# A change to a kernel

A Trainium2 kernel in raw Bass. Each change is traced through the code before it is run; then its result is given, and at the end why.

## The inputs

From the reference program:

~~~python
kernel_name = 'mk_sandwich_d1_jaxref_r4_da72ca'
_drawn_inputs = setup_inputs
def setup_inputs(seed: int=0):
    np.random.seed(seed)
    _w = jnp.asarray
    def _L0_attn_setup():
        import jax, jax.numpy as jnp
        import numpy as np
        DIM = 256
        DIM_HEAD = 64
        HEADS = DIM // DIM_HEAD
        B, N = (2, 512)
        LN_EPS = 1e-05
        RMS_EPS = 1e-08
        def _rmsnorm(x, gamma):
            d = x.shape[-1]
            norm = jnp.linalg.norm(x, axis=-1, keepdims=True) * d ** (-0.5)
            return x / jnp.maximum(norm, RMS_EPS) * gamma
        def _layernorm(x, gamma, beta):
            mu = jnp.mean(x, axis=-1, keepdims=True)
            var = jnp.var(x, axis=-1, keepdims=True)
            return (x - mu) * jax.lax.rsqrt(var + LN_EPS) * gamma + beta
        key = jax.random.key(seed)
        ks = jax.random.split(key, 8)
        s = DIM ** (-0.5)
        return {'x': jax.random.normal(ks[0], (B, N, DIM), dtype=jnp.float32), 'ln_gamma': jnp.ones((DIM,), jnp.float32), 'ln_beta': jnp.zeros((DIM,), jnp.float32), 'q_gamma': jnp.ones((DIM_HEAD,), jnp.float32), 'k_gamma': jnp.ones((DIM_HEAD,), jnp.float32), 'w_q': jax.random.normal(ks[1], (DIM, DIM), jnp.float32) * s, 'w_k': jax.random.normal(ks[2], (DIM, DIM), jnp.float32) * s, 'w_v': jax.random.normal(ks[3], (DIM, DIM), jnp.float32) * s, 'w_o': jax.random.normal(ks[4], (DIM, DIM), jnp.float32) * s, 'b_o': jnp.zeros((DIM,), jnp.float32)}
    _L0_attn_in = _L0_attn_setup()
    def _L0_ffn_setup():
        import jax, jax.numpy as jnp
        import numpy as np
        B, S, H, E = (2, 2048, 256, 8)
        SCALE = 0.5
        key = jax.random.key(seed)
        k1, k2 = jax.random.split(key)
        x = jax.random.normal(k1, (B, S, H), dtype=jnp.float32)
        gate_w = jax.random.normal(k2, (E, H), dtype=jnp.float32) * 0.02
        coeff = SCALE * (1.0 + 0.05 * jnp.arange(E, dtype=jnp.float32))
        expert_w = coeff[:, None, None] * jnp.eye(H, dtype=jnp.float32)
        return {'x': x, 'gate_w': gate_w, 'expert_w': expert_w}
    _L0_ffn_in = _L0_ffn_setup()
    _d = {'L0_attn_x': _L0_attn_in['x'], 'L0_attn_ln_gamma': _L0_attn_in['ln_gamma'], 'L0_attn_ln_beta': _L0_attn_in['ln_beta'], 'L0_attn_q_gamma': _L0_attn_in['q_gamma'], 'L0_attn_k_gamma': _L0_attn_in['k_gamma'], 'L0_attn_w_q': _L0_attn_in['w_q'], 'L0_attn_w_k': _L0_attn_in['w_k'], 'L0_attn_w_v': _L0_attn_in['w_v'], 'L0_attn_w_o': _L0_attn_in['w_o'], 'L0_attn_b_o': _L0_attn_in['b_o'], 'L0_ffn_gate_w': _L0_ffn_in['gate_w'], 'L0_ffn_expert_w': _L0_ffn_in['expert_w']}
    _x0 = _d['L0_attn_x']
    _d['L0_attn_x'] = jax.random.normal(jax.random.fold_in(jax.random.key(seed), 1), (2, 2048, 256), dtype=_x0.dtype)
    del _x0
    return _d
def setup_inputs(seed=0):
    import zlib
    import numpy as np
    out = dict(_drawn_inputs(seed))
    spreads = {'L0_attn_ln_gamma': (1.0, 0.2),
     'L0_attn_ln_beta': (0.0, 0.1),
     'L0_attn_q_gamma': (1.0, 0.2),
     'L0_attn_k_gamma': (1.0, 0.2),
     'L0_attn_b_o': (0.0, 0.1)}
    factors = {}
    for name, (base, spread) in spreads.items():
        noise = np.random.default_rng([zlib.crc32(name.encode()), seed]).standard_normal(out[name].shape)
        drawn = base * np.exp(spread * noise) if base else spread * noise
        out[name] = jnp.asarray(drawn.astype(out[name].dtype))
    for name, factor in factors.items():
        out[name] = (out[name] * factor).astype(out[name].dtype)
    return out
~~~

## The kernel

This version passes the check below. Parts that the changes do not touch are left out, as marked.

~~~python
import math
from contextlib import ExitStack
import concourse.bass as bass
from concourse import mybir
def build(nc, x, wqkvT, woT, weT, wgT, ln_gamma, ln_beta, q_gamma, k_gamma, b_o, out):
    f32, f32r, f16, u32 = mybir.dt.float32, mybir.dt.float32r, mybir.dt.float16, mybir.dt.uint32
    ALU, ACT, AX = mybir.AluOpType, mybir.ActivationFunctionType, mybir.AxisListType
    P = 128
    NB, N, D = x.shape
    DH = q_gamma.shape[0]
    H = D // DH
    KH = D // P
    NE = wgT.shape[1]
    NT = N // P
    TG = 4
    NG = NT // TG
    QB = 1024
    NQB = N // QB
    QT = QB // P
    BANK = 512
    STEPS = NQB * NT
    LAG = 4
    NEF, NEP = 4, 4
# ... lines 24 to 30 stand in the diff
    TOP = 10.5
    nc.disable_value_cache = True
    with ExitStack() as ctx:
        def sb(name, shape, dt):
            return ctx.enter_context(nc.sbuf_tensor(name, shape, dt))
        def sem(name):
            return ctx.enter_context(nc.semaphore(name))
        x_all = sb("x_all", [P, NT, D], f32)
        wqkv_h, wqkv_l = (sb(n, [P, KH, 3 * D], f32r) for n in ("wqkv_h", "wqkv_l"))
        wo_h, wo_l = (sb(n, [P, KH, D], f32r) for n in ("wo_h", "wo_l"))
        we_h, we_l = (sb(n, [P, KH, NE * D], f32r) for n in ("we_h", "we_l"))
        wg_h, wg_l = (sb(n, [P, KH, NE], f32r) for n in ("wg_h", "wg_l"))
# ... lines 43 to 45 left out
        attn = sb("attn", [P, H * NQB * QT, DH], f32)
# ... lines 47 to 50 left out
        y_h, y_l = (sb(n, [P, KH, TG * P], f32r) for n in ("y_h", "y_l"))
        n_h, n_l = (sb(n, [P, KH, TG * P], f32r) for n in ("n_h", "n_l"))
        e_f32 = e_f[:, :, :].rearrange("p s n -> p (s n)")
        y_f = e_f32[:, 0:KH * TG * P].rearrange("p (k n) -> p k n", k=KH)
        sq = [e_f32[:, (2 + i) * 2 * D:(3 + i) * 2 * D] for i in range(2)]
        e_l16 = e_l[:, :, :].rearrange("p s n -> p (s n)")
        qk_n = [e_l16[:, i * 4 * D:(i + 1) * 4 * D].bitcast(f32) for i in range(2)]
        e_h16 = e_h[:, :, :].rearrange("p s n -> p (s n)")
        xhat = e_h16[:, 0:2 * TG * D].bitcast(f32).rearrange("p (t d) -> p t d", d=D)
        qk_s = [a[:, 2048:2048 + 6 * H * DH].rearrange("p (h c) -> p h c", h=2 * H)
                for a in (e_h16, e_l16)]
        q_sq = e_h16[:, 3584:3584 + 2 * D].bitcast(f32)
# ... lines 63 to 71 stand in the diff
        gam, bet = (sb(n, [P, KH], f32) for n in ("gam", "bet"))
        gam_row, bet_row = (e_f32[:, i * D:(i + 1) * D] for i in range(2))
        bo_row = sb("bo_row", [P, D], f32)
        qg_row, kg_row = (sb(n, [P, DH], f32) for n in ("qg_row", "kg_row"))
        gq = sb("gq", [P, DH], f32)
# ... lines 77 to 79 left out
        mv = sb("mv", [P, TG, 2], f32)
        var, sd, rs = (sb(n, [P, TG], f32) for n in ("var", "sd", "rs"))
# ... lines 82 to 87 left out
        nbias = sb("nbias", [P, H], f32)
        rl = sb("rl", [P, H, NT], f32)
        gs = sb("gs", [P, TG, NE], f32)
        gm = sb("gm", [P, TG], f32)
        hot = sb("hot", [P, TG, NE], f32)
# ... lines 93 to 99 stand in the diff
        ps_S = [bank(0, 2), bank(2, 2)]
        ps_O = bank(4, 4).rearrange("p (b c) -> p b c", c=BANK)[:, :, 0:2 * VW].rearrange(
            "p b (q c) -> p b q c", c=VW)
        ps_T = bank(0, 2).rearrange("p (k c) -> p k c", k=KH)
        ps_QK = [bank(2), bank(3)]
        ps_V = [bank(4)[:, 0:D], bank(5)[:, 0:D]]
        ps_TQ = bank(6).bitcast(f16)[:, 0:H * P]
        ps_TK = bank(7).bitcast(f16)[:, 0:2 * H * P]
# ... lines 108 to 114 stand in the diff
        raw_wqkv = raw_q[:, 0:KH * 3 * D].rearrange("p (k n) -> p k n", k=KH)
        raw_wo = raw_q[:, KH * 3 * D:KH * 4 * D].rearrange("p (k n) -> p k n", k=KH)
        raw_wg = sb("raw_wg", [P, KH, NE], f32)
        CQ, CESC, CV, CIV = (c_[:, i:i + 1] for i in range(4))
        tmp = [c_[:, i:i + 1] for i in range(4, 16)]
        owned = {}
        def sems(owner, names, first=2):
            made = [sem("s_" + n) for n in names.split()]
            owned.setdefault(owner, []).extend((m, first) for m in made)
            return made
        def start_of(s):
            return next((first for group in owned.values() for m, first in group if m is s), 0)
        def wait(eng, s, value):
            eng.wait_ge(s, value + start_of(s))
        def start_up(eng, owner):
            for s, first in owned.get(owner, []):
# ... lines 131 to 149 stand in the diff
            ap = ap.unsqueeze(axis)
            shape = list(ap.shape)
            shape[axis] = n
            return ap.to_broadcast(shape)
        def groups(eng, body):
            body(0, first=True)
            with eng.Fori(1, NG - 1) as gi:
                body(gi)
            body(NG - 1, last=True)
        class Chain:
            def __init__(self, eng, s, per):
                self.eng, self.s, self.per = eng, s, per
            def begin(self, g, n=0):
                self.g, self.n = g, n
            def link(self, ins):
                ins.then_inc(self.s, 1)
# ... lines 166 to 174 left out
        def _(sp):
            sp.dma_start(x_all[:, 0:TG, :], x_d[:, 0:TG, :]).then_inc(s_x, 16)
            sp.dma_start(raw_wqkv, wqkvT.rearrange("(k p) n -> p k n", p=P)).then_inc(s_wq, 16)
            sp.dma_start(raw_wo, woT.rearrange("(k p) n -> p k n", p=P)).then_inc(s_wq, 16)
            with sp.Fori(1, NG) as gi:
                wait(sp, s_x, gi * 16)
                sp.dma_start(x_all[:, bass.ds(gi * TG, TG), :], x_d[:, bass.ds(gi * TG, TG), :]).then_inc(s_x, 16)
            def store(b, gi):
                g = b * NG + gi
                wait(sp, s_fin, g + 1)
                sp.dma_start(out_d[:, bass.ds(g * TG, TG), :], x_all[:, bass.ds(gi * TG, TG), :]).then_inc(s_out, 16)
            with sp.Fori(0, NB - 1) as b:
                with sp.Fori(0, NG) as gi:
# ... lines 188 to 191 left out
                    sp.dma_start(x_all[:, bass.ds(gi * TG, TG), :], x_d[:, bass.ds((g + NG) * TG, TG), :]).then_inc(s_x, 16)
# ... lines 193 to 196 left out
        def _(pool):
# ... lines 198 to 201 left out
            for e in range(NE):
                pool.memset(rank[:, e:e + 1], float(NE - e)).then_inc(s_rank, 1)
            for i in range(2 * H):
                pool.memset(rcol[:, i:i + 1], 1.0 if i < H else 1.0 / KSCALE).then_inc(s_rank, 1)
            pool.memset(v_mm[:, :, DH:DH + 1], 1.0).then_inc(s_ones, 1)
# ... lines 207 to 211 left out
            with pool.Fori(0, NB) as b:
                with pool.Fori(0, NG) as gi:
                    for t in range(TG):
# ... lines 215 to 218 left out
                        pool.tensor_tensor(qv, qv, spread(gq[:, :], 1, H), ALU.mult).then_inc(s_qg, 1)
                        wait(pool, s_qg, n + 1)
                        wait(pool, s_qs, n)
                        pool.tensor_tensor(q_sq[:, :], qn, qn, ALU.mult).then_inc(s_q2, 1)
                with pool.Fori(0, H * NQB) as u:
                    unit = b * H * NQB + u
# ... lines 225 to 272 stand in the diff
            start_up(act, "act")
            for col, src in ((gam, ln_gamma), (bet, ln_beta)):
                for k in range(KH):
                    act.dma_start(col[:, k:k + 1], src[k * P:(k + 1) * P].rearrange("(p o) -> p o", o=1)).then_inc(s_small, 16)
            for dst, src in ((gam_row, ln_gamma), (bet_row, ln_beta), (bo_row, b_o), (qg_row, q_gamma), (kg_row, k_gamma)):
                act.dma_start(dst[:, :], src.partition_broadcast(P)).then_inc(s_small, 16)
# ... lines 279 to 281 left out
            act.activation(wqkv_h[:, :, :], raw_wqkv, ACT.Copy).then_inc(s_wh, 1)
            act.activation(wo_h[:, :, :], raw_wo, ACT.Copy).then_inc(s_wh, 1)
            wait(act, s_small, 160)
            act.activation(wg_h[:, :, :], raw_wg[:, :, :], ACT.Copy).then_inc(s_wh, 1)
            act.activation(xhat[:, 0:KH, :], raw_wqkv[:, :, 2 * D:3 * D], ACT.Square, accum_out=part[:, 0:1]).then_inc(s_prepA, 1)
            act.activation(sq[0][:, 0:D], gam_row[:, :], ACT.Square, accum_out=part[:, 1:2]).then_inc(s_prepA, 1)
            act.activation(sq[0][:, D:2 * D], bet_row[:, :], ACT.Square, accum_out=part[:, 2:3]).then_inc(s_prepA, 1)
            wait(act, s_we, 16)
            act.activation(we_h[:, :, :], raw_we, ACT.Copy).then_inc(s_wh, 1)
            wait(act, s_prep, 6)
            act.activation(tmp[7], tmp[6], ACT.Sqrt).then_inc(s_prepA, 1)
            with act.Fori(0, NB) as b:
# ... lines 294 to 296 left out
                def affine(g, dst, done):
                    for k in range(KH):
                        act.activation(dst[:, k, :], ps_T[:, k, :], ACT.Identity, bias=bet[:, k:k + 1],
                                       scale=gam[:, k:k + 1]).then_inc(done, 1)
# ... lines 301 to 326 left out
                def a_act(gi, first=False, last=False):
                    g = b * NG + gi
                    for t in range(TG):
                        n, at = g * TG + t, gi * TG + t
# ... lines 331 to 351 left out
                act.activation(nm[:, 0:H], bank(0)[:, 0:H], ACT.Sqrt).then_inc(s_mx, 1)
                wait(act, s_nb, 2 * b + 2)
                def exp_step(hh, h, k):
                    s = hh * STEPS + k
                    wait(act, s_S, s + 1)
                    if not (isinstance(h, int) and k < NEF):
                        wait(act, s_El, s - NEF + 1)
                    act.activation(e_f[:, k % NEF, :], ps_S[k % 2], ACT.Exp, bias=bias_of(h), scale=CESC).then_inc(s_E, 1)
                    j = k - 1
                    if j in ACT_H:
                        if not (isinstance(h, int) and j < NEP):
                            wait(act, s_PV, s - NEP)
                        wait(act, s_E, s)
                        act.activation(e_h[:, j % NEP, :], e_f[:, j % NEF, :], ACT.Copy).then_inc(s_EhA, 1)
                def bias_of(h):
                    return nbias[:, h:h + 1] if isinstance(h, int) else nbias[:, bass.ds(h, 1)]
                def head_act(b, h):
                    hh = b * H + h
                    for k in range(STEPS):
                        exp_step(hh, h, k)
# ... lines 372 to 409 stand in the diff
            wait(dve, s_prepP, 1)
            wait(dve, s_prepA, 3)
            dve.tensor_scalar(tmp[4], part[:, 1:2], float(D), None, ALU.mult).then_inc(s_prep, 1)
            wait(dve, s_prep, 1)
            dve.tensor_tensor(tmp[5], tmp[4], part[:, 2:3], ALU.add).then_inc(s_prep, 1)
            wait(dve, s_prep, 2)
            dve.tensor_scalar(tmp[8], bank(0)[:, 0:1], 2.0, None, ALU.mult).then_inc(s_prep, 1)
            wait(dve, s_prep, 3)
            dve.tensor_tensor(tmp[9], tmp[5], tmp[8], ALU.mult).then_inc(s_prep, 1)
# ... lines 419 to 421 left out
            dve.tensor_scalar(tmp[6], tmp[10], 2.0 ** -28, None, ALU.mult).then_inc(s_prep, 1)
            wait(dve, s_small, 160)
            dve.tensor_tensor(gq[:, :], qg_row[:, :], kg_row[:, :], ALU.mult).then_inc(s_prep, 1)
            wait(dve, s_prep, 7)
            dve.tensor_reduce(tmp[0], gq[:, :], AX.X, ALU.max, apply_absolute_value=True).then_inc(s_prep, 1)
            wait(dve, s_prep, 8)
            dve.tensor_scalar(tmp[1], tmp[0], 1e-30, 1.0 / QMAX, ALU.max, ALU.mult).then_inc(s_prep, 1)
# ... lines 429 to 439 left out
            dve.tensor_scalar(CESC, tmp[3], 1.0 / (KSCALE * math.sqrt(DH)), None, ALU.mult).then_inc(s_prep, 1)
            wait(dve, s_prep, 16)
            dve.tensor_scalar(gq[:, :], gq[:, :], CQ, None, ALU.mult).then_inc(s_const, 1)
            for i, (w, hi, lo) in enumerate(((raw_wqkv, wqkv_h, wqkv_l), (raw_wo, wo_h, wo_l), (raw_wg[:, :, :], wg_h, wg_l), (raw_we, we_h, we_l))):
                wait(dve, s_wh, i + 1)
                dve.tensor_tensor(lo[:, :, :], w, hi[:, :, :].bitcast(f32), ALU.subtract).then_inc(s_ws, 1)
            ln_a = Chain(dve, s_dve, 2 * TG + 1)
            qk_a = Chain(dve, s_dq, 2)
            with dve.Fori(0, NB) as b:
# ... lines 449 to 504 left out
                def a_dve(gi, first=False, last=False):
                    g = b * NG + gi
                    for t in range(TG):
                        n, at = g * TG + t, gi * TG + t
# ... lines 509 to 536 left out
                dve.tensor_scalar(nbias[:, :], nm[:, 0:H], CESC, None, ALU.mult).then_inc(s_nb, 1)
                wait(dve, s_nb, 2 * b + 1)
                dve.tensor_scalar(nbias[:, :], nbias[:, :], -KSCALE * math.sqrt(DH), TOP, ALU.mult, ALU.add).then_inc(s_nb, 1)
                def parts(hh, h, k):
                    s = hh * STEPS + k
                    if not (isinstance(h, int) and k < NEP):
                        wait(dve, s_PV, s - NEP + 1)
                    if k in ACT_H:
                        wait(dve, s_EhA, hh * len(ACT_H) + act_h(k) + 1)
                    else:
                        wait(dve, s_E, s + 1)
                        dve.tensor_copy(e_h[:, k % NEP, :], e_f[:, k % NEF, :]).then_inc(s_EhD, 1)
                        wait(dve, s_EhD, hh * (STEPS - len(ACT_H)) + k - act_h(k) + 1)
                    dve.tensor_tensor(e_l[:, k % NEP, :], e_f[:, k % NEF, :], e_h[:, k % NEP, :], ALU.subtract).then_inc(s_El, 1)
                def move_out(unit):
                    wait(dve, s_PV, unit * NT + NT)
                    wait(dve, s_sum, unit)
# ... lines 554 to 566 left out
                wait(dve, s_sum, b * H * NQB + H * NQB)
                dve.reciprocal(rl[:, :, :], lsum[:, :].rearrange("p (h t) -> p h t", h=H)).then_inc(s_rl, 1)
                wait(dve, s_rl, 2 * b + 1)
                dve.tensor_scalar(rl[:, :, :], rl[:, :, :], CIV, None, ALU.mult).then_inc(s_rl, 1)
                front = Chain(dve, s_c, 2 * (2 * TG + 1))
# ... lines 572 to 583 stand in the diff
                    front.follow()
                    dve.sem_inc(s_held, 1)
                    for t in range(TG):
                        front.link(dve.bn_aggr(mv[:, t, :], st[:, t, :]))
                    front.follow()
                    dve.tensor_scalar(var[:, :], mv[:, :, 1], LN_EPS, None, ALU.add).then_inc(s_var3, 1)
                def projected(g):
                    front.begin(g)
                    wait(dve, s_xa, g)
                    for i in range(2):
                        wait(dve, s_Y, 2 * g + i + 1)
                        dve.tensor_tensor(y[:, 2 * i:2 * i + 2, :], ps_Y[i].rearrange("p (t d) -> p t d", d=D),
                                          spread(bo_row[:, :], 1, 2), ALU.add).then_inc(s_yb, 1)
                    wait(dve, s_yb, 2 * g + 2)
                    variances(lambda t: y[:, t, :])
                def normal_y(g):
                    wait(dve, s_sd3, 2 * g + 1)
                    front.link(dve.reciprocal(rs[:, :], sd[:, :]))
                    front.follow()
                    for t in range(TG):
                        dve.tensor_scalar(y[:, t, :], y[:, t, :], mv[:, t, 0:1], rs[:, t:t + 1], ALU.subtract,
                                          ALU.mult).then_inc(s_yn, 1)
                def second_stats(g, gi):
                    wait(dve, s_xa, g + 1)
                    wait(dve, s_yn, g * TG + TG)
                    variances(lambda t: x_tile(gi, t))
                def normal_x(g, gi):
# ... lines 611 to 632 stand in the diff
                    own.follow()
                    own.link(dve.tensor_tensor(hot[:, :, :], gs[:, :, :], bc(gm[:, :]), ALU.is_equal))
                    own.follow()
                    own.link(dve.tensor_tensor(hot[:, :, :], hot[:, :, :], rk, ALU.mult))
                    own.follow()
                    own.link(dve.tensor_reduce(gm[:, :], hot[:, :, :], AX.X, ALU.max))
                    own.follow()
# ... lines 640 to 663 stand in the diff
                        last5.begin(g)
                    last5.link(dve.bn_stats(st5[:, t, :], xe_tile(gi, t)))
                def sum_variances(g):
                    last5.follow()
                    dve.sem_inc(s_held, 1)
                    for t in range(TG):
# ... lines 670 to 722 stand in the diff
            def split_mm(dst, terms, start=True):
                n = len(terms)
                for i, (l, r) in enumerate(terms):
                    ins = pe.matmul(dst, l, r, start=(i == 0), stop=(i == n - 1))
                return ins
            wait(pe, s_ones, 1)
            wait(pe, s_prepA, 1)
            pe.matmul(bank(0)[:, 0:1], ones[:, :], part[:, 0:1], start=True, stop=True).then_inc(s_prepP, 1)
# ... lines 731 to 733 left out
            def transpose_group(g, done):
                for k in range(KH):
                    for t in range(TG):
                        ins = pe.transpose(ps_T[:, k, t * P:(t + 1) * P], xhat[:, t, k * P:(k + 1) * P], ident[:, :])
                ins.then_inc(done, 1)
            def three(t, w_h, w_l, c0, c1, a_h=y_h, a_l=y_l):
                tok = slice(t * P, (t + 1) * P)
                return [(a[:, k, tok], w[:, k, c0:c1]) for a, w in ((a_h, w_h), (a_l, w_h), (a_h, w_l)) for k in range(KH)]
            def project(n, t):
# ... lines 743 to 745 left out
                split_mm(ps_V[t % 2], three(t % TG, wqkv_h, wqkv_l, 2 * D, 3 * D)).then_inc(s_P, 1)
            def transpose_qk(n, t):
# ... lines 748 to 753 left out
                for h in range(H):
                    for a in range(2):
                        ins = pe.transpose(ps_TK[:, (2 * h + a) * P:(2 * h + a + 1) * P],
                                           qs[:, H + h, a * DH:(a + 2) * DH], ident16[:, :])
                ins.then_inc(s_T2, 1)
            with pe.Fori(0, NB) as b:
# ... lines 760 to 788 left out
                def scores(hh, h, k):
                    s = hh * STEPS + k
                    qb, j = k // NT, k % NT
                    first = isinstance(h, int)
# ... lines 793 to 795 left out
                    for a in range(2):
# ... lines 797 to 800 left out
                        for c in range(QB // BANK):
                            at = qb * QB + c * BANK
                            qt = q_T[:, h * N + at:h * N + at + BANK] if first else q_T[:, bass.ds(h * N + at, BANK)]
                            ins = pe.matmul(ps_S[k % 2][:, c * BANK:(c + 1) * BANK], kt, qt, start=(a == 0), stop=(a == 1),
                                            skip_group_check=True)
                    nc.disable_value_cache = True
                    ins.then_inc(s_S, 1)
                def pv(hh, h, k, unit):
# ... lines 809 to 811 left out
                    at = j * H + h
# ... lines 813 to 815 left out
                    for q in range(QT):
                        if j == 0 and q % (QT // 2) == 0:
                            wait(pe, s_Oev, 2 * unit - 1 + q // (QT // 2))
                        for e, w in ((e_h, VW), (e_l, DH + 1)):
                            ins = pe.matmul(ps_O[:, q // 2, q % 2, 0:w], e[:, k % NEP, q * P:(q + 1) * P], v(w),
# ... lines 821 to 823 left out
                    ins.then_inc(s_PV, 1)
# ... lines 825 to 834 left out
                with pe.Fori(1, H) as h:
                    head_pe(b, h)
                for k in range(STEPS - LAG, STEPS):
                    pv(b * H + H - 1, H - 1, k, b * H * NQB + H * NQB - 1)
                wait(pe, s_ws, 4)
                def attention_T(g):
                    wait(pe, s_at, g + 1)
# ... lines 842 to 893 stand in the diff
    from concourse.bass_utils import run_bass_kernel_spmd
    def get(name):
        return np.asarray(inputs[name])
    we = get("L0_ffn_expert_w")
# ... lines 898 to 916 left out
~~~

## The check

Each version is built for the chip and then run in the instruction-level simulator with its race detector on. The run must end, and the outputs must be finite and agree with the reference within bounds. A version can fail by a data race, a semaphore race, a deadlock, NaN or inf, wrong values, a read of memory that it has not written, or a refusal by the build. The simulator fills memory that was never written with NaN and refuses most reads of bytes that still belong to an earlier tile.

## Change 1, to the kernel above

~~~diff
--- before.py
+++ after.py
@@ -24,7 +24,10 @@
     VW = DH + 1 + DH
     VS = VW + 1
     XR = 4
-    NX = NE
+    BY_ACT = (1, 3)
+    BY_DVE = [e for e in range(NE) if e not in BY_ACT]
+    NX, NA = len(BY_DVE), len(BY_ACT)
+    GATE = 6
     LN_EPS, RMS_EPS = 1e-5, 1e-8
     KSCALE = 32.0
     QMAX = 512.0
@@ -63,9 +66,11 @@
         k32 = k_T[:, :, :].rearrange("p a n -> p (a n)").bitcast(f32)
         q32 = q_T[:, :].bitcast(f32)
         xa = q32[:, 0:TG * D].rearrange("p (t d) -> p t d", d=D)
-        xn = q32[:, TG * D:2 * TG * D].rearrange("p (t d) -> p t d", d=D)
+        g_T = q32[0:NE, TG * D:TG * (D + P)]
         xe = k32[:, 0:NT * D].rearrange("p (t d) -> p t d", d=D)
-        f_b = k32[:, NT * D:(NT + 2) * D].rearrange("p (i d) -> p i d", d=D)
+        f_b, f_c = (k32[:, (NT + i) * D:(NT + i + 2) * D].rearrange("p (i d) -> p i d", d=D)
+                    for i in (0, 2))
+        halves = ((y_h, y_l), (n_h, n_l))
         ident = sb("ident", [P, P], f32)
         ident16 = sb("ident16", [P, P], f16)
         ones = sb("ones", [P, P], f32)
@@ -93,7 +98,7 @@
         rank = sb("rank", [P, NE], f32)
         st5 = sb("st5", [P, TG, 6], f32)
         mv5 = sb("mv5", [P, TG, 2], f32)
-        var5, sd5, rs5 = (sb(n, [P, TG], f32) for n in ("var5", "sd5", "rs5"))
+        var5, sd5, rs5, nb5 = (sb(n, [P, TG], f32) for n in ("var5", "sd5", "rs5", "nb5"))
         banks = ctx.enter_context(nc.psum_tensor("banks", [P, 8 * BANK], f32))
         def bank(i, n=1):
             return banks[:, i * BANK:(i + n) * BANK]
@@ -108,7 +113,8 @@
         ps_X = [bank(2 + i) for i in range(XR)]
         ps_Y = [bank(6), bank(7)]
         ps_T3 = bank(6, 2).rearrange("p (k c) -> p k c", k=KH)
-        ps_G = bank(0)[:, 0:TG * NE]
+        ps_GT = bank(0)[0:NE, :]
+        ps_G = bank(1)[:, 0:TG * NE]
         raw_we = k_T[:, :, :].rearrange("p a n -> p (a n)").bitcast(f32)[:, 0:KH * NE * D].rearrange(
             "p (k n) -> p k n", k=KH)
         raw_q = q_T[:, :].bitcast(f32)
@@ -131,19 +137,19 @@
                 eng.sem_inc(s, first)
         s_x, s_small, s_wq, s_we, s_out = (sem("s_" + n) for n in "x small wq we out".split())
         s_id, s_rank, s_ones, s_qg, s_q2 = sems("pool", "id rank ones qg q2")
-        s_att, s_sum, s_at, s_xa, s_fs, s_fin = sems("pool", "att sum at xa fs fin")
+        s_att, s_sum, s_at, s_xa, s_fa, s_fs, s_fin = sems("pool", "att sum at xa fa fs fin")
         s_prep, s_const, s_ws = sems("dve", "prep const ws")
         s_dve, s_dq, s_var, s_xh, s_ys, s_ss, s_qkn, s_lo, s_vl, s_qe, s_qs, s_mxD, s_nb = sems(
             "dve", "dve dq var xh ys ss qkn lo vl qe qs mxD nb")
         s_held, = sems("dve", "held")
         s_EhD, s_El, s_Oev = sems("dve", "EhD El Oev")
-        s_c, s_rl, s_al, s_yb, s_var3, s_yn, s_xn, s_nl, s_Gr, s_c5, s_var5, s_f5 = sems(
-            "dve", "c rl al yb var3 yn xn nl Gr c5 var5 f5")
+        s_c, s_rl, s_al, s_yb, s_var3, s_yn, s_xn, s_nl, s_Gr, s_c5, s_var5, s_nb5 = sems(
+            "dve", "c rl al yb var3 yn xn nl Gr c5 var5 nb5")
         s_Xr, = sems("dve", "Xr", NX + 1)
         s_prepA, s_wh, s_sd, s_y, s_yh, s_sq, s_vh, s_nr, s_hi, s_ke, s_mx = sems("act", "prepA wh sd y yh sq vh nr hi ke mx")
-        s_E, s_EhA, s_ah, s_sd3, s_nh, s_sd5, s_xc = sems("act", "E EhA ah sd3 nh sd5 xc")
+        s_E, s_EhA, s_ah, s_sd3, s_nh, s_sd5, s_f5, s_XA, s_gT = sems("act", "E EhA ah sd3 nh sd5 f5 XA gT")
         s_prepP, s_T, s_P, s_T2, s_mxT, s_mxB = sems("pe", "prepP T P T2 mxT mxB")
-        s_S, s_PV, s_T3, s_Y, s_T4, s_G, s_X = sems("pe", "S PV T3 Y T4 G X")
+        s_S, s_PV, s_T3, s_Y, s_T4, s_GT, s_G, s_X = sems("pe", "S PV T3 Y T4 GT G X")
         x_d = x.rearrange("b (t p) d -> p (b t) d", p=P)
         out_d = out.rearrange("b (t p) d -> p (b t) d", p=P)
         def spread(ap, axis, n):
@@ -225,48 +231,47 @@
                     wait(pool, s_Oev, 2 * unit + 2)
                     pool.tensor_tensor(attn[:, bass.ds(u * QT, QT), :], ov[:, :, 0:DH], ov[:, :, DH + 1:], ALU.add).then_inc(s_att, 1)
                     pool.tensor_copy(lsum[:, bass.ds(u * QT, QT)], ov[:, :, DH]).then_inc(s_sum, 1)
+                def tiles(gi, n=TG, t=0):
+                    return slice(gi * TG + t, gi * TG + t + n)
                 def normalise(gi):
-                    tiles = bass.ds(gi * TG, TG)
                     wait(pool, s_T3, b * NG + gi)
                     pool.tensor_tensor(xa.rearrange("p t (h d) -> p h t d", h=H),
-                                       attn[:, :, :].rearrange("p (h t) d -> p h t d", h=H)[:, :, tiles, :],
-                                       spread(rl[:, :, tiles], 3, DH), ALU.mult).then_inc(s_at, 1)
+                                       attn[:, :, :].rearrange("p (h t) d -> p h t d", h=H)[:, :, tiles(gi), :],
+                                       spread(rl[:, :, tiles(gi)], 3, DH), ALU.mult).then_inc(s_at, 1)
                 def residual(gi):
                     g = b * NG + gi
                     y = y_f[:, :, :].rearrange("p k (t d) -> p (k t) d", d=D)
                     wait(pool, s_yn, g * TG + TG)
-                    xg = x_all[:, bass.ds(gi * TG, TG), :]
-                    pool.tensor_tensor(xg, xg, y, ALU.add).then_inc(s_xa, 1)
+                    pool.tensor_tensor(x_all[:, tiles(gi), :], x_all[:, tiles(gi), :], y, ALU.add).then_inc(s_xa, 1)
                 def expert_sum(gi, t):
                     n = (b * NG + gi) * TG + t
-                    xt = xe[:, bass.ds(gi * TG + t, 1), :].rearrange("p o d -> p (o d)")
-                    wait(pool, s_Xr, n * NE + NE)
-                    pool.tensor_tensor(xt, xt, f_b[:, t % 2, :], ALU.add).then_inc(s_fs, 1)
+                    xt = xe[:, gi * TG + t, :]
+                    wait(pool, s_Xr, n * NX + NX)
+                    wait(pool, s_T4, b * NG + gi + 1)
+                    pool.tensor_tensor(xt, xt, f_b[:, t % 2, :], ALU.add).then_inc(s_fa, 1)
+                    wait(pool, s_fa, n + 1)
+                    pool.tensor_tensor(xt, xt, f_c[:, t % 2, :], ALU.add).then_inc(s_fs, 1)
                 def finish(gi):
                     g = b * NG + gi
                     wait(pool, s_f5, g * TG + TG)
-                    xg = x_all[:, bass.ds(gi * TG, TG), :]
-                    pool.tensor_tensor(xg, xg, xe[:, bass.ds(gi * TG, TG), :], ALU.add).then_inc(s_fin, 1)
-                def c_pool(gi, first=False, last=False, more=True):
-                    for t in range(TG):
-                        expert_sum(gi, t)
-                        if t == 1 and not last:
-                            residual(gi + 1)
-                        if t == 1 and not first:
-                            finish(gi - 1)
-                        if t == 1 and more:
-                            normalise(gi + 2)
+                    pool.tensor_tensor(x_all[:, tiles(gi), :], x_all[:, tiles(gi), :], xe[:, tiles(gi), :], ALU.add).then_inc(s_fin, 1)
                 wait(pool, s_rl, 2 * b + 2)
                 wait(pool, s_att, b * H * NQB + H * NQB)
                 wait(pool, s_S, (b * H + H) * STEPS)
                 normalise(0)
                 normalise(1)
                 residual(0)
-                c_pool(0, first=True)
-                with pool.Fori(1, NG - 2) as gi:
-                    c_pool(gi)
-                c_pool(NG - 2, more=False)
-                c_pool(NG - 1, last=True, more=False)
+                for gi in range(NG):
+                    if gi + 2 < NG:
+                        normalise(gi + 2)
+                    for t in range(2):
+                        expert_sum(gi, t)
+                    if gi + 1 < NG:
+                        residual(gi + 1)
+                    if gi:
+                        finish(gi - 1)
+                    for t in range(2, TG):
+                        expert_sum(gi, t)
                 finish(NG - 1)
         @block.scalar
         def _(act):
@@ -372,38 +377,65 @@
                 head_act(b, 0)
                 with act.Fori(1, H) as h:
                     head_act(b, h)
-                def front_act(g):
+                def high_attention(g, gi):
                     wait(act, s_T3, g + 1)
-                    wait(act, s_Y, 2 * g)
-                    act.activation(y_h[:, :, :], ps_T3, ACT.Copy).then_inc(s_ah, 1)
+                    if gi >= 2:
+                        wait(act, s_X, (g - 1) * TG * XR)
+                    act.activation(halves[gi % 2][0][:, :, :], ps_T3, ACT.Copy).then_inc(s_ah, 1)
                 def root3(g, i):
                     wait(act, s_var3, 2 * g + i + 1)
                     act.activation(sd[:, :], var[:, :], ACT.Sqrt).then_inc(s_sd3, 1)
                 def high_n(g, gi):
-                    wait(act, s_xn, g * TG + TG)
-                    act.activation(xe[:, bass.ds(gi * TG, TG), :], xn, ACT.Copy).then_inc(s_xc, 1)
                     wait(act, s_T4, g + 1)
-                    wait(act, s_X, g * TG * XR)
-                    act.activation(n_h[:, :, :], ps_T, ACT.Copy).then_inc(s_nh, 1)
+                    wait(act, s_Y, 2 * g + 2)
+                    act.activation(halves[gi % 2][0][:, :, :], ps_T, ACT.Copy).then_inc(s_nh, 1)
+                def move_gate(g):
+                    wait(act, s_GT, g + 1)
+                    wait(act, s_G, g)
+                    act.activation(g_T, ps_GT, ACT.Copy).then_inc(s_gT, 1)
+                def weigh(g, t):
+                    n = g * TG + t
+                    if t == 0:
+                        wait(act, s_Gr, (g + 1) * GATE)
+                    wait(act, s_fs, n - 1)
+                    for e, f in zip(BY_ACT, (f_c, f_b)):
+                        wait(act, s_X, n * XR + e // 2 + 1)
+                        act.activation(f[:, t % 2, :], ps_X[e // 2][:, (e % 2) * D:(e % 2) * D + D], ACT.Copy,
+                                       scale=hot[:, t, e:e + 1]).then_inc(s_XA, 1)
                 def root5(g):
                     wait(act, s_var5, g + 1)
                     act.activation(sd5[:, :], var5[:, :], ACT.Sqrt).then_inc(s_sd5, 1)
-                def c_act(gi, first=False, last=False):
-                    g = b * NG + gi
-                    if not last:
-                        front_act(g + 1)
-                    if not first:
+                def normal_sums(g, gi):
+                    wait(act, s_nb5, g + 1)
+                    for t in range(TG):
+                        xt = xe[:, gi * TG + t, :]
+                        act.activation(xt, xt, ACT.Identity, bias=nb5[:, t:t + 1], scale=rs5[:, t:t + 1]).then_inc(s_f5, 1)
+                g0 = b * NG
+                high_attention(g0, 0)
+                root3(g0, 0)
+                root3(g0, 1)
+                high_n(g0, 0)
+                for gi in range(NG):
+                    g, more = g0 + gi, gi + 1 < NG
+                    if more:
+                        high_attention(g + 1, gi + 1)
+                    move_gate(g)
+                    weigh(g, 0)
+                    if gi:
                         root5(g - 1)
-                    if not last:
+                    weigh(g, 1)
+                    if more:
                         root3(g + 1, 0)
+                    if gi:
+                        normal_sums(g - 1, gi - 1)
+                    weigh(g, 2)
+                    if more:
                         root3(g + 1, 1)
+                    weigh(g, 3)
+                    if more:
                         high_n(g + 1, gi + 1)
-                front_act(b * NG)
-                root3(b * NG, 0)
-                root3(b * NG, 1)
-                high_n(b * NG, 0)
-                groups(act, c_act)
-                root5(b * NG + NG - 1)
+                root5(g0 + NG - 1)
+                normal_sums(g0 + NG - 1, NG - 1)
         @block.vector
         def _(dve):
             start_up(dve, "dve")
@@ -572,12 +604,13 @@
                 last5 = Chain(dve, s_c5, 2 * TG + 1)
                 y = y_f[:, :, :].rearrange("p k (t d) -> p (k t) d", d=D)
                 def x_tile(gi, t):
-                    return x_all[:, bass.ds(gi * TG + t, 1), :].rearrange("p o d -> p (o d)")
+                    return x_all[:, gi * TG + t, :]
                 def xe_tile(gi, t):
-                    return xe[:, bass.ds(gi * TG + t, 1), :].rearrange("p o d -> p (o d)")
-                def low_attention(g):
+                    return xe[:, gi * TG + t, :]
+                def low_attention(g, gi):
                     wait(dve, s_ah, g + 1)
-                    dve.tensor_tensor(y_l[:, :, :], ps_T3, y_h[:, :, :].bitcast(f32), ALU.subtract).then_inc(s_al, 1)
+                    hi, lo = halves[gi % 2]
+                    dve.tensor_tensor(lo[:, :, :], ps_T3, hi[:, :, :].bitcast(f32), ALU.subtract).then_inc(s_al, 1)
                 def variances(src):
                     for t in range(TG):
                         front.link(dve.bn_stats(st[:, t, :], src(t)))
@@ -611,22 +644,21 @@
                     wait(dve, s_sd3, 2 * g + 2)
                     front.link(dve.reciprocal(rs[:, :], sd[:, :]))
                     front.follow()
-                    wait(dve, s_T4, g)
-                    wait(dve, s_xc, g)
-                    for t in range(TG):
-                        dve.tensor_scalar(xn[:, t, :], x_tile(gi, t), mv[:, t, 0:1], rs[:, t:t + 1], ALU.subtract,
+                    for t in range(TG):
+                        dve.tensor_scalar(xe_tile(gi, t), x_tile(gi, t), mv[:, t, 0:1], rs[:, t:t + 1], ALU.subtract,
                                           ALU.mult).then_inc(s_xn, 1)
-                def low_n(g):
+                def low_n(g, gi):
                     wait(dve, s_nh, g + 1)
-                    dve.tensor_tensor(n_l[:, :, :], ps_T, n_h[:, :, :].bitcast(f32), ALU.subtract).then_inc(s_nl, 1)
-                GATE = 6
+                    hi, lo = halves[gi % 2]
+                    dve.tensor_tensor(lo[:, :, :], ps_T, hi[:, :, :].bitcast(f32), ALU.subtract).then_inc(s_nl, 1)
                 def choose(g):
                     own = Chain(dve, s_Gr, GATE)
                     own.begin(g)
                     bc = lambda a: spread(a, 2, NE)
                     rk = spread(rank[:, :], 1, TG)
                     wait(dve, s_G, g + 1)
-                    wait(dve, s_Xr, g * TG * NE)
+                    wait(dve, s_Xr, g * TG * NX)
+                    wait(dve, s_XA, g * TG * NA)
                     own.link(dve.tensor_copy(gs[:, :, :], ps_G.rearrange("p (t e) -> p t e", e=NE)))
                     own.follow()
                     own.link(dve.tensor_reduce(gm[:, :], gs[:, :, :], AX.X, ALU.max))
@@ -640,24 +672,20 @@
                     own.link(dve.tensor_tensor(hot[:, :, :], rk, bc(gm[:, :]), ALU.is_equal))
                     own.follow()
                     assert own.n == GATE
-                def select(g, gi, t):
-                    m = (g * TG + t) * NE
-                    if t == 0:
-                        wait(dve, s_xc, g + 1)
-                    for e in range(NE):
-                        if e % 2 == 0:
-                            wait(dve, s_X, (g * TG + t) * XR + e // 2 + 1)
-                        if e >= 2:
-                            wait(dve, s_Xr, m + e - 1)
-                        src, w = ps_X[e // 2][:, (e % 2) * D:(e % 2) * D + D], hot[:, t, e:e + 1]
-                        fb = f_b[:, t % 2, :]
-                        if e == 1:
-                            wait(dve, s_fs, g * TG + t - 1)
-                            dve.tensor_scalar(fb, src, w, None, ALU.mult).then_inc(s_Xr, 1)
-                        else:
-                            a = xe_tile(gi, t) if e % 2 == 0 else fb
-                            dve.scalar_tensor_tensor(out=a, in0=src, scalar=w, in1=a, op0=ALU.mult,
-                                                     op1=ALU.add).then_inc(s_Xr, 1)
+                def select(g, gi, t, experts=BY_DVE):
+                    n = g * TG + t
+                    for e in experts:
+                        i = BY_DVE.index(e)
+                        wait(dve, s_X, n * XR + e // 2 + 1)
+                        if e == 0 and t == 0:
+                            wait(dve, s_T4, g + 1)
+                        if e - 2 in BY_DVE:
+                            wait(dve, s_Xr, n * NX + BY_DVE.index(e - 2) + 1)
+                        elif e:
+                            wait(dve, s_XA, n * NA + BY_ACT.index(e - 2) + 1)
+                        a = xe_tile(gi, t) if e % 2 == 0 else f_b[:, t % 2, :]
+                        dve.scalar_tensor_tensor(out=a, in0=ps_X[e // 2][:, (e % 2) * D:(e % 2) * D + D],
+                                                 scalar=hot[:, t, e:e + 1], in1=a, op0=ALU.mult, op1=ALU.add).then_inc(s_Xr, 1)
                 def sum_stats(g, gi, t):
                     wait(dve, s_fs, g * TG + t + 1)
                     if t == 0:
@@ -670,53 +698,54 @@
                         last5.link(dve.bn_aggr(mv5[:, t, :], st5[:, t, :]))
                     last5.follow()
                     dve.tensor_scalar(var5[:, :], mv5[:, :, 1], LN_EPS, None, ALU.add).then_inc(s_var5, 1)
-                def normal_sum(g, gi):
+                def sum_factors(g):
                     wait(dve, s_sd5, g + 1)
+                    last5.begin(g, 2 * TG)
+                    wait(dve, s_f5, g * TG)
                     last5.link(dve.reciprocal(rs5[:, :], sd5[:, :]))
                     last5.follow()
-                    for t in range(TG):
-                        dve.tensor_scalar(xe_tile(gi, t), xe_tile(gi, t), mv5[:, t, 0:1], rs5[:, t:t + 1], ALU.subtract,
-                                          ALU.mult).then_inc(s_f5, 1)
-                def c_dve(gi, first=False, last=False):
-                    g = b * NG + gi
-                    if not last:
-                        low_attention(g + 1)
-                    choose(g)
-                    select(g, gi, 0)
-                    if not first:
-                        last5.begin(g - 1)
-                        last5.n = TG - 1
-                        sum_stats(g - 1, gi - 1, TG - 1)
-                        sum_variances(g - 1)
-                    if not last:
-                        projected(g + 1)
-                    select(g, gi, 1)
-                    if not first:
-                        normal_sum(g - 1, gi - 1)
-                    if not last:
-                        normal_y(g + 1)
-                    sum_stats(g, gi, 0)
-                    select(g, gi, 2)
-                    if not last:
-                        second_stats(g + 1, gi + 1)
-                    sum_stats(g, gi, 1)
-                    if not last:
-                        normal_x(g + 1, gi + 1)
-                    select(g, gi, 3)
-                    sum_stats(g, gi, 2)
-                    if not last:
-                        low_n(g + 1)
+                    dve.scalar_tensor_tensor(out=nb5[:, :], in0=mv5[:, :, 0], scalar=-1.0, in1=rs5[:, :], op0=ALU.mult,
+                                             op1=ALU.mult).then_inc(s_nb5, 1)
                 g0 = b * NG
-                low_attention(g0)
+                low_attention(g0, 0)
                 projected(g0)
                 normal_y(g0)
                 second_stats(g0, 0)
                 normal_x(g0, 0)
-                low_n(g0)
-                groups(dve, c_dve)
+                low_n(g0, 0)
+                for gi in range(NG):
+                    g, more = g0 + gi, gi + 1 < NG
+                    if more:
+                        low_attention(g + 1, gi + 1)
+                    choose(g)
+                    select(g, gi, 0)
+                    if gi:
+                        last5.begin(g - 1, TG - 1)
+                        sum_stats(g - 1, gi - 1, TG - 1)
+                        sum_variances(g - 1)
+                    if more:
+                        projected(g + 1)
+                    select(g, gi, 1)
+                    if gi:
+                        sum_factors(g - 1)
+                    if more:
+                        normal_y(g + 1)
+                    sum_stats(g, gi, 0)
+                    select(g, gi, 2)
+                    if more:
+                        second_stats(g + 1, gi + 1)
+                    sum_stats(g, gi, 1)
+                    if more:
+                        normal_x(g + 1, gi + 1)
+                    select(g, gi, 3, BY_DVE[:4])
+                    if more:
+                        low_n(g + 1, gi + 1)
+                    select(g, gi, 3, BY_DVE[4:])
+                    sum_stats(g, gi, 2)
+                last5.begin(g0 + NG - 1, TG - 1)
                 sum_stats(g0 + NG - 1, NG - 1, TG - 1)
                 sum_variances(g0 + NG - 1)
-                normal_sum(g0 + NG - 1, NG - 1)
+                sum_factors(g0 + NG - 1)
         @block.tensor
         def _(pe):
             start_up(pe, "pe")
@@ -842,52 +871,64 @@
                     wait(pe, s_yb, 2 * g)
                     for k in range(KH):
                         for t in range(TG):
-                            ins = pe.transpose(ps_T3[:, k, t * P:(t + 1) * P],
-                                               xa[:, t, k * P:(k + 1) * P], ident[:, :])
+                            ins = pe.transpose(ps_T3[:, k, t * P:(t + 1) * P], xa[:, t, k * P:(k + 1) * P], ident[:, :])
                     ins.then_inc(s_T3, 1)
-                def project_attention(g):
+                def project_attention(g, gi):
                     wait(pe, s_al, g + 1)
                     for i in range(2):
                         for t in range(2 * i, 2 * i + 2):
-                            ins = split_mm(ps_Y[i][:, (t % 2) * D:(t % 2 + 1) * D], three(t, wo_h, wo_l, 0, D))
+                            ins = split_mm(ps_Y[i][:, (t % 2) * D:(t % 2 + 1) * D],
+                                           three(t, wo_h, wo_l, 0, D, *halves[gi % 2]))
                         ins.then_inc(s_Y, 1)
-                def norm_T(g):
+                def norm_T(g, gi):
                     wait(pe, s_xn, g * TG + TG)
-                    wait(pe, s_Gr, g * 6)
+                    wait(pe, s_Gr, g * GATE)
                     for k in range(KH):
                         for t in range(TG):
-                            ins = pe.transpose(ps_T[:, k, t * P:(t + 1) * P],
-                                               xn[:, t, k * P:(k + 1) * P], ident[:, :])
+                            ins = pe.transpose(ps_T[:, k, t * P:(t + 1) * P], xe[:, gi * TG + t, k * P:(k + 1) * P], ident[:, :])
                     ins.then_inc(s_T4, 1)
-                def gate(g):
+                def gate(g, gi):
+                    hi, lo = halves[gi % 2]
                     wait(pe, s_nl, g + 1)
-                    for t in range(TG):
-                        ins = split_mm(ps_G[:, t * NE:(t + 1) * NE], three(t, wg_h, wg_l, 0, NE, n_h, n_l))
+                    split_mm(ps_GT, [(w[:, k, :], a[:, k, :]) for a, w in ((hi, wg_h), (lo, wg_h), (hi, wg_l))
+                                     for k in range(KH)]).then_inc(s_GT, 1)
+                def gate_T(g):
+                    wait(pe, s_gT, g + 1)
+                    for t in range(TG):
+                        ins = pe.transpose(ps_G[:, t * NE:(t + 1) * NE], g_T[:, t * P:(t + 1) * P], ident[0:NE, 0:NE])
                     ins.then_inc(s_G, 1)
-                def experts(g, t):
-                    for c in range(XR):
-                        wait(pe, s_Xr, (g * TG + t) * NE - NE + 2 * c + 2)
-                        split_mm(ps_X[c], three(t, we_h, we_l, c * BANK, (c + 1) * BANK, n_h, n_l)).then_inc(s_X, 1)
-                def c_pe(gi, last=False):
-                    g = b * NG + gi
-                    if not last:
-                        attention_T(g + 1)
-                    gate(g)
-                    experts(g, 0)
-                    if not last:
-                        project_attention(g + 1)
-                    for t in range(1, TG):
-                        experts(g, t)
-                    if not last:
-                        norm_T(g + 1)
+                def experts(g, gi, t, chunks):
+                    n = g * TG + t
+                    for c in chunks:
+                        pair = (2 * c, 2 * c + 1)
+                        wait(pe, s_Xr, (n - 1) * NX + 1 + max(BY_DVE.index(e) for e in pair if e in BY_DVE))
+                        for e in pair:
+                            if e in BY_ACT:
+                                wait(pe, s_XA, (n - 1) * NA + 1 + BY_ACT.index(e))
+                        split_mm(ps_X[c], three(t, we_h, we_l, c * BANK, (c + 1) * BANK, *halves[gi % 2])).then_inc(s_X, 1)
                 wait(pe, s_E, (b * H + H) * STEPS)
                 wait(pe, s_Oev, 2 * (b * H * NQB + H * NQB))
-                attention_T(b * NG)
-                project_attention(b * NG)
-                norm_T(b * NG)
-                with pe.Fori(0, NG - 1) as gi:
-                    c_pe(gi)
-                c_pe(NG - 1, last=True)
+                g0 = b * NG
+                attention_T(g0)
+                project_attention(g0, 0)
+                attention_T(g0 + 1)
+                norm_T(g0, 0)
+                for gi in range(NG):
+                    g, more = g0 + gi, gi + 1 < NG
+                    gate(g, gi)
+                    experts(g, gi, 0, range(1))
+                    gate_T(g)
+                    experts(g, gi, 0, range(1, XR))
+                    if more:
+                        project_attention(g + 1, gi + 1)
+                    for t in (1, 2):
+                        experts(g, gi, t, range(XR))
+                    experts(g, gi, 3, range(2))
+                    if more:
+                        norm_T(g + 1, gi + 1)
+                    experts(g, gi, 3, range(2, XR))
+                    if gi + 2 < NG:
+                        attention_T(g + 2)
 def kernel(**inputs):
     import numpy as np
     import concourse.bacc as bacc
~~~

### Trace

1. Hunks in order.
 - Constants: `BY_ACT=(1,3)`, `BY_DVE=[0,2,4,5,6,7]`, `NX=6`, `NA=2`, `GATE=6`.
 - Views: `xn` gives way to `g_T` (q32 columns 1024..1535, partitions 0..7); `f_c` is added after `f_b` in k32; `halves` pairs y and n.
 - `nb5` is new. `ps_GT` is bank 0, partitions 0..7; `ps_G` moves to bank 1.
 - Semaphores `fa nb5 XA gT GT` are added, `xc` goes, `f5` moves to ACT.
 - Pool: static groups and a two-add `expert_sum`.
 - ACT: ping-pong halves, `move_gate`, `weigh`, `normal_sums`.
 - DVE: `normal_x` writes `xe`, `select` has six experts, `sum_factors`.
 - PE: transposed gate, `gate_T`, chunked `experts`, early `attention_T`.

2. Sizes: N=2048, D=256, H=4, NT=16, NG=4, NB=2. `f_c` occupies k32 columns 4608..5119. The line declaring `k_T` is left out. `ps_TK` holds 2·H blocks of P, which suggests 2H rows of N fp16, or 8192 fp32 columns. `g_T` ends at column 1536, inside the range of the old `xn`. `nb5` adds 16 bytes per partition.

3. Can the first waits go wrong? Starts are 2, and 7 for `s_Xr`. `weigh` at n=0 waits `s_fs` for -1+2=1. `experts` at n=0, chunk 0, waits `s_Xr` for -6+1+0+7=2 and `s_XA` for -2+1+0+2=1. Chunk 3 waits 0+7=7. All are met by `start_up`. In a middle trip n=5, chunk 1 waits `s_Xr` 24+1+1=26 (expert 2 of tile 4) and `s_XA` 8+1+1=10 (expert 3 of tile 4). These match the emission order. At n=31, chunk 2 waits 180+1+3=184, expert 5 of tile 30.

4. Is the expert sum complete? Expert 1 goes to `f_c`, expert 3 to `f_b` by `zip(BY_ACT, (f_c, f_b))`. DVE adds 0, 2, 4, 6 into `xe`, which already holds the normalised x, and 5, 7 into `f_b`. For e=5, `e - 2` is 3, so it waits `s_XA` for 2n+2, both ACT writes. e=7 waits `s_Xr` for 6n+4, expert 5 done. Pool waits 6n+6, which carries the ACT writes through DVE, then `s_fa` between its two adds. ACT reuses slot t%2 after `s_fs` n-1, the sum of tile n-2. The sum is right and ordered.

5. `xe` is now the transpose source. Can `select` overwrite it too early? e=0 at t=0 waits `s_T4` g+1, and PE raised that after `s_xn`. Later tiles follow on the same queue. `normal_sums` waits `s_nb5`, behind statistics that waited for `s_fs`, so ACT's in-place write comes after Pool's add and DVE's reads. `finish` waits `s_f5`.

6. Halves. `high_attention(2)` writes y halves used by experts of group 0 and waits `s_X` (g-1)·16, here 16 for g=2: all of group 0. Group 3 waits 32. `high_n` rewrites the same pair after `s_Y` 2g+2, when projection has read it. `low_n` follows `s_nh`. Groups 0 and 1 of a batch follow PE's completed phase through `s_T3`.

7. Banks 0, 1, 6, 7. `norm_T(g)` waits `s_Gr` g·6, so `ps_G` was read; `ps_GT` was read before `s_gT`, which precedes it. `gate` waits `s_nl`, after both reads of `ps_T`. `gate_T` waits `s_gT`. `attention_T(g)` waits `s_yb` 2g, the previous projection's reads; `project_attention` waits `s_al`, after both reads of `ps_T3`.

8. Operands. The gate matmul has K=128, M=8, N=512 in one bank; `g_T` is transposed from [8,128] to [128,8] with `ident[0:NE, 0:NE]`. ACT Copy takes a [P,1] scale from `hot`, a form the Trainium skill gives for ACTIVATE. `nb5` = -mean·rs5 with `scale=rs5` gives the old (x-mean)·rs5.

9. Banks 2 and 3: do DVE and ACT meet there? DVE expert 0 reads bank 2 columns 0..255 and ACT expert 1 reads columns 256..511; both wait for `s_X` n·4+1. Nothing orders these reads. The same holds for experts 2 and 3 in bank 3. The Trainium skill's PSUM page says that two engines reading one bank and quadrant together raise a collision on the chip. No byte is shared and neither access writes. PE's next write waits for both engines, as step 3 shows. Whether the check's detector counts two reads is not in the printed lines, so this stays the one open exposure.

10. Deadlock, middle trip gi=1, g=1. DVE: `low_attention(2)` needs `s_ah` 3, ACT's first item, which needs T3 3 and X 16. PE issued both at the end of trip 0: its `attention_T(2)` needs Pool's `normalise(2)`, first in Pool's trip 0, and `s_yb` 4, from trip 0's `projected(1)`. Then `weigh(1,0)` feeds `select(1,0)`, then `root5(0)`, then `weigh(1,1)`. `residual(2)` needs `normal_y(2)`, which needs `root3(2,0)`, after `weigh(1,1)`; that needs `s_fs` 4, from trip 0. `finish(0)` needs `normal_sums(0)`, which needs `sum_factors(0)`, placed after `select(1,1)`.

11. End of a trip: `select(3, BY_DVE[:4])` includes experts 4 and 5, whose chunk 2 follows `norm_T(g+1)` on PE. Does `norm_T` need a later DVE item? It needs `s_xn` and `s_Gr`, both earlier. `low_n` needs `high_n`, after `weigh(3)`, which of tile 3's chunks needs only 0 and 1. The last trip omits the `more` items and closes with `sum_factors`.

12. Chain counts: `last5` goes from 3 through 4 and 8; `begin(g, 8)` then links to 9, equal to `per`. `sum_factors` waits `s_f5` g·4 before rewriting `rs5` and `nb5`. The next batch's phase A lines are left out; DVE has seen the last `s_fs`, and Pool runs `finish` before its own next-batch work.

13. Weighing: values, sizes, semaphore counts and engine orders all close. The riskiest new access is the ACT read beside the DVE read in banks 2 and 3; the line that keeps the data itself safe is the pair of `s_Xr` and `s_XA` waits in `experts`. If paired reads are counted as a bank conflict, B comes first. As no write is unordered, the forecast leans towards a pass.

Verdict before the run: it passes the check (chance of passing: 62 in 100).

### Result

The version failed with a data race.

~~~text
PsumBankConflict: PSUM bank conflict (core 0): DVE READ(banks) and the earlier Activation READ(banks) both use PSUM bank 2, partitions 0-31, and nothing orders them: the earlier instruction is Activation instruction #335 and engine DVE is only synchronized with Activation instructions through #334.
Prior Instruction I-3637 : ACT Activation wait:S[s_X]>=R[Activation_tmp_3634] out=[dt.float32@k_T_set+4608:[[8192, 128], [1, 256]]] in=[dt.float32@banks_set+1280:[[4096, 128], [1, 256]], 0, dt.float32@hot_set+1:[[32, 128], [1, 1]], 0] func=ActivationFunctionType.Copy  update:S[s_XA]++1
Current Instruction I-8072 : DVE TensorScalarPtr wait:S[s_T4]>=R[DVE_tmp_8069] out=[dt.float32@k_T_set:[[8192, 128], [1, 256]]] in=[dt.float32@banks_set+1024:[[4096, 128], [1, 256]], dt.float32@hot_set:[[32, 128], [1, 1]], dt.float32@k_T_set:[[8192, 128], [1, 256]]] op0=AluOpType.mult reverse0=False op1=AluOpType.add reverse1=False apply_transpose=False is_tensor_scalar_addr=False is_scalar_tensor_tensor=True is_tensor_tensor_scan=False negate_second_output=False  update:S[s_Xr]++1
~~~

## Trying a fix

Step 9 found this: ACT I-3637 reads `banks_set+1280`, expert 1, and DVE I-8072 reads `banks_set+1024`, expert 0, both in bank 2 with no order between them. Bank 3 repeats it. Giving ACT experts 0 and 1 leaves each bank one reader.

~~~diff
--- before.py
+++ after.py
@@ -25,5 +25,5 @@
     VS = VW + 1
     XR = 4
-    BY_ACT = (1, 3)
+    BY_ACT = (0, 1)
     BY_DVE = [e for e in range(NE) if e not in BY_ACT]
     NX, NA = len(BY_DVE), len(BY_ACT)
@@ -678,5 +678,5 @@
                         i = BY_DVE.index(e)
                         wait(dve, s_X, n * XR + e // 2 + 1)
-                        if e == 0 and t == 0:
+                        if e == BY_DVE[0] and t == 0:
                             wait(dve, s_T4, g + 1)
                         if e - 2 in BY_DVE:
@@ -902,5 +902,7 @@
                     for c in chunks:
                         pair = (2 * c, 2 * c + 1)
-                        wait(pe, s_Xr, (n - 1) * NX + 1 + max(BY_DVE.index(e) for e in pair if e in BY_DVE))
+                        by_dve = [BY_DVE.index(e) for e in pair if e in BY_DVE]
+                        if by_dve:
+                            wait(pe, s_Xr, (n - 1) * NX + 1 + max(by_dve))
                         for e in pair:
                             if e in BY_ACT:
~~~

Bank 2 is now read by ACT alone and banks 3 to 5 by DVE alone. Expert 2 takes over the `s_T4` wait, expert 3 waits for both ACT copies, and chunk 0 waits only for `s_XA`, whose first targets 1 and 2 meet the start of 2. `NX` and `NA` stay 6 and 2, and no space is added. The remaining risk is a second fault that the early stop hid, perhaps at the entry to the next batch, where lines are left out. Chance of passing: 85 in 100.

The patched version passed the check.

The pass confirms that the reported pair is gone and that no later fault stops this check. The pair in bank 3, which no run reported, was mended with it; the patched version was not run on a chip. It cures the fault: in the expert phase ACT alone reads bank 2. One wait exceeds the need: expert 2 waits for ACT's expert 0 copy, though they share neither bank nor output, which gives up that overlap.

## Why change 1 failed

The rule that decides is that two engines must not use one PSUM bank and quadrant at once, reads against reads and disjoint columns included. It comes from the message and from the Trainium skill's PSUM page. Before the change DVE alone read all eight experts, so no two engines read banks 2 to 5 side by side in the expert phase.

A chip would be harmed when the reads overlap: the page measured `PSUM_COLLISION` and mostly wrong data for ScalarE and VectorE reads at disjoint columns. This kernel on a chip: not run.

The trace in hindsight. Step 9 found the pair, then set it aside: "No byte is shared and neither access writes." It left open whether the detector counts two reads, although the rule asks for neither a write nor a shared byte. The page it cited also says that colliding readers mostly get wrong data; the step mentioned only the collision. The breach of the page's rule could be seen before any run.

Step 13 then says that "engine orders all close" and that "no write is unordered", of which the first contradicts step 9 and the second, though true, is the wrong test. Its claim that the `s_Xr` and `s_XA` waits in `experts` keep "the data itself safe" is false too: they hold back PE's next write, but they do not order the two reads, which can return wrong data when they overlap. Step 7 visited banks 0, 1, 6 and 7; banks 2 and 3 were the ones where two engines now read side by side.

The recounted numbers hold: `f_c` at 4608, 26 and 10 for n=5, and 184 for n=31.

To carry over. When a change moves some accesses of a PSUM bank to another engine, list each bank and 32-partition quadrant with the engines that touch it, and require an order between every two accesses to it from different engines, reads against reads and disjoint columns included.
